# A change to a kernel

A Trainium2 kernel in raw Bass. Each change is traced through the code before it is run; then its result is given, and at the end why.

## The inputs

From the reference program:

~~~python
kernel_name = 'mk_prb_d2_jaxref_r8_598f20'
~~~

The reference program's inputs, by name, type and shape:

~~~text
L0_attn_x: float32 [8, 512, 128]
L0_attn_gamma: float32 [128]
L0_attn_w_qkv: float32 [128, 3072]
L0_attn_w_out: float32 [1024, 128]
L0_attn_pm_k: float32 [16, 16, 64]
L0_attn_pm_v: float32 [16, 16, 64]
L0_ffn_Wg: float32 [8, 128, 128]
L0_ffn_Wu: float32 [8, 128, 128]
L0_ffn_Wd: float32 [8, 128, 128]
L0_ffn_Wr: float32 [128, 8]
L0_ffn_temperature: float32 [1]
L1_attn_w_qkv: float32 [128, 384]
L1_attn_w_out: float32 [128, 128]
L1_ffn_Wg: float32 [128, 8]
L1_ffn_bg: float32 [8]
L1_ffn_W1: float32 [8, 128, 128]
L1_ffn_b1: float32 [8, 128]
L1_ffn_W2: float32 [8, 128, 128]
L1_ffn_b2: float32 [8, 128]
~~~

## The kernel

This version passes the check below. Parts that the changes do not touch are left out, as marked.

~~~python
from contextlib import ExitStack
import math
import numpy as np
import concourse.bass as bass
from concourse import mybir
F32 = mybir.dt.float32
F32R = mybir.dt.float32r
BF16 = mybir.dt.bfloat16
F16 = mybir.dt.float16
ALU = mybir.AluOpType
ACT = mybir.ActivationFunctionType
AX = mybir.AxisListType.X
P = 128
BATCH = 8
S = 512
NT = S // P
H = 16
DH0 = 64
DH1 = P // H
SEG = 64
PM = 16
HH = H // 2
CH = HH // 2
NE = 8
GH = 4
NG = H // GH
VW = 32
NB = 7
MASKED = -1e30
# ... lines 30 to 32 left out
MROW = 96
# ... lines 34 to 73 left out
LOADED = 3
# ... lines 75 to 82 left out
def bank_plan():
# ... lines 84 to 115 left out
    jobs += [(("hidden", e), "gelu_made", e + 1) for e in range(NE) if e not in EXPERT_AT.values()]
# ... lines 117 to 133 left out
    plan, age, last, held = {}, list(range(NB)), {}, set()
    for job, sem, count in jobs:
# ... lines 136 to 138 left out
        if job[0] == "o1":
            held.discard(plan["pv1", job[1]][0])
        age.remove(bank)
        age.append(bank)
        plan[job] = (bank, last.get(bank))
        last[bank] = (sem, count)
    for job, (bank, before) in plan.items():
        if before is None:
            plan[job] = (bank, (last[bank][0], last[bank][1] - PER[last[bank][0]]))
    return plan
Q_FIRST = 2
PLAN = bank_plan()
START = {"x1_ready": 1, "stored": 1, "y1_turned": 1, "y1_copied": 1}
START.update({sem: PER[sem] for bank, (sem, count) in PLAN.values() if count <= 0})
def build(nc, ins, out):
    plan = PLAN
    with ExitStack() as ctx:
# ... lines 156 to 161 stand in the diff
        s_clear = ctx.enter_context(nc.semaphore("buffers_cleared"))
        banks = ctx.enter_context(nc.psum_tensor("banks", [P, 8, 512], F32))
        ysum = banks[:, NB, :]
        def bank(job):
            return banks[:, plan[job][0], :]
        aq = [sb(f"aq{i}", [P, H, P], F32R) for i in range(2)]
        wv = [sb(f"wv{i}", [P, H * DH0], F32R) for i in range(2)]
        wg = [sb(f"wg{i}", [P, NE, P], F32R) for i in range(2)]
        wu = [sb(f"wu{i}", [P, NE, P], F32R) for i in range(2)]
        w1 = [sb(f"w1{i}", [P, NE, P], F32R) for i in range(2)]
        qk1 = [sb(f"qk1{i}", [P, 4, P], F32R) for i in range(2)]
        wo0 = sb("wo0", [P, H // 2, P], F32)
        wd = sb("wd", [P, NE, P], F32)
        w2 = sb("w2", [P, NE, P], F32)
        gpm = sb("gpm", [P, H * PM], F32)
        gpm16 = sb("gpm16", [P, H * PM], F16)
        pmv = sb("pmv", [P, H // 2, P], F32)
        small = sb("small", [P, 3 * P + 8 + 8 + 8 + 8 + 4], F32)
        wv1, wo1, ident = small[:, 0:P], small[:, P:2 * P], small[:, 2 * P:3 * P]
        wr = small[:, 3 * P:3 * P + 8]
        wgate = small[:, 3 * P + 8:3 * P + 16]
        bg = small[:, 3 * P + 16:3 * P + 24]
        b1T = small[:, 3 * P + 24:3 * P + 32]
        gam, gam8, temp, rtemp = (small[:, 3 * P + 32 + i:3 * P + 33 + i] for i in range(4))
        b2 = sb("b2", [NE, P], F32)
        rank = sb("rank", [P, NT, NE], F32)
# ... lines 188 to 191 left out
        identb = sb("identb", [P, P], BF16)
        mask0 = sb("mask0", [P, SEG], BF16)
        mask1 = sb("mask1", [P, S], BF16)
        selr = sb("selr", [P, CH, P], F32R)
        selw = sb("selw", [24, NE, P], BF16)
        selpm = sb("selpm", [2 * HH, P], BF16)
        neg = sb("neg", [P, SEG], BF16)
        QS = sb("QS", [P, LOADED, GH, S], BF16)
        KS = sb("KS", [P, LOADED, GH, S], BF16)
        QS8 = QS[:, 0:2, :, :].rearrange("p a h t -> p (a h) t")
        big = sb("big", [P, 12288], F32)
# ... lines 203 to 205 left out
        PT = big[:, 8192:12288].rearrange("p (t h q) -> p t h q", t=NT, h=HH)
# ... lines 207 to 210 left out
        xin = sb("xin", [P, NT, P], F32)
# ... lines 212 to 216 left out
        hT = sb("hT", [P, S], F32)
# ... lines 218 to 223 left out
        half = sb("half", [P, NT], F32)
        rt = sb("rt", [P, 16, NT, NE], F32)
# ... lines 226 to 242 left out
        ohT = glu[0:NE, :]
        gm = ppm[0:NE, 0:S // 2].bitcast(BF16)
        mT1 = glc[0:2 * GH, 0, :].bitcast(BF16).rearrange("p (a t) -> p a t", a=2)
        o1v = spread[:, 0, :].rearrange("p (t h d) -> p t h d", t=NT, h=H)
        rdn = sb("rdn", [P, NT, GH], F32)
        mx1 = sb("mx1", [P, 2, NT, GH], F32)
        mp1 = sb("mp1", [P, NT, 2, GH], BF16)
        ov = oT
        scratch = nc.dram_tensor("scratch", [2, TERMS, P, S], BF16, kind="Internal").ap()
# ... lines 252 to 286 stand in the diff
                    return b * PER[name] + START.get(name, 0) + n
                sp.wait_ge(sem["x1_ready"], up("x1_ready", 0))
                sp.dma_start(x[:, :, :], x_d[bass.ds(b, 1), :, :].rearrange("a (t p) d -> p (a t) d", p=P)).then_inc(sem["residual_loaded"], 16)
                sp.wait_ge(sem["xn_ready"], up("xn_ready", NT))
                sp.dma_start(xin[:, :, :], x_d[bass.ds(b + 1, 1), :, :].rearrange("a (t p) d -> p (a t) d", p=P)).then_inc(sem["x_loaded"], 16)
                sp.wait_ge(sem["scores_made"], up("scores_made", NT))
                sp.nop(nofuse=True)
                rows0(up, 1)
                for part, first, n in Q_TERMS:
                    sp.wait_ge(sem["rope"], up("rope", (4, 6, 7)[part]))
                    sp.dma_start(scratch[0, first:first + n].rearrange("m p t -> p m t"),
                                 pq[:, 0, part:part + 1, :].broadcast_to([P, n, S])).then_inc(sem["parts_stored"], 16)
                for parts, first in K_TERMS:
                    sp.wait_ge(sem["rope"], up("rope", 7 + (4, 6, 7)[parts - 1]))
                    sp.dma_start(scratch[1, first:first + parts].rearrange("m p t -> p m t"), pq[:, 1, 0:parts, :]).then_inc(sem["parts_stored"], 16)
                sp.wait_ge(sem["parts_stored"], up("parts_stored", PER["parts_stored"]))
                def load_group(g):
                    for j, dst in enumerate((QS, KS)):
                        sp.dma_start(dst[0:TERMS * DH1, g % LOADED, :, :],
                                     scratch[j].rearrange("m (d h) t -> (m d) h t", h=H)[:, GH * g:GH * (g + 1), :])\
                            .then_inc(sem[f"parts_loaded{g % LOADED}"], 16)
                def rows_group(g):
                    sp.wait_ge(sem["maxT1_copied"], up("maxT1_copied", g + 1))
                    sp.dma_start(mrows1[g].rearrange("j h t -> (j h) t"), mT1[:, g % 2, :]).then_inc(sem[f"max1_stored{g % 2}"], 16)
                    sp.wait_ge(sem[f"max1_stored{g % 2}"], up(f"max1_stored{g % 2}", 16 * (g // 2 + 1)))
                    sp.dma_start(QS[MROW:MROW + 2, g % LOADED, :, :], mrows1[g]).then_inc(sem[f"max1_rows{g % 2}"], 16)
                for g in range(LOADED):
                    load_group(g)
                for g in range(NG):
                    rows_group(g)
                    if g + 2 >= LOADED and g + 2 < NG:
                        sp.wait_ge(sem["scores1_made"], up("scores1_made", NEJ * (g + 3 - LOADED)))
                        load_group(g + 2)
                sp.wait_ge(sem["scores1_made"], up("scores1_made", N1))
                sp.nop(nofuse=True)
                rows0(lambda name, n: up(name, n + PER[name]), 0)
                sp.wait_ge(sem["out_ready"], up("out_ready", 1))
                sp.dma_start(out_d[bass.ds(b, 1), :, :].rearrange("a (t p) d -> p (a t) d", p=P), yout[:, :, :]).then_inc(sem["stored"], 16)
            sp.wait_ge(sem["stored"], BATCH * PER["stored"] + START["stored"])
# ... lines 326 to 347 stand in the diff
                return pe.matmul(o, w[0], m[1], start=False, stop=last, skip_group_check=True)
            def turn(o, src, wait, dt=F32, rows=P):
                o = o if dt == F32 else o.bitcast(BF16)
                for t in range(NT):
                    wait(t)
                    mm = pe.transpose(o[0:rows, P * t:P * (t + 1)], src(t), (ident if dt == F32 else identb[:, :]))
                return mm
            def turn_h(up, claim):
                turn(claim("hT"), lambda t: hn[:, t, :], lambda t: pe.wait_ge(sem["h_ready"], up("h_ready", t + 1)))\
                    .then_inc(sem["hT_made"], 1)
            def queries(up, claim, a, heads):
                pe.wait_ge(sem["h_splits"], up("h_splits", 2))
                for h in heads:
                    o = claim(("q", a, h))
                    three(o, [w[:, HH * a + h, :] for w in aq], [m[:, :] for m in hTs]).then_inc(sem["q_made"], 1)
            def values0(up, claim, a, tiles):
                for t in tiles:
                    o = claim(("v", a, t))
                    three(o, [m[:, P * t:P * (t + 1)] for m in hTs], [w[:, S * a:S * (a + 1)] for w in wv])\
                        .then_inc(sem["v_made"], 1)
            def rough0(up, claim, a):
                o = claim(("rough_pm", a))
                pe.wait_ge(sem["h_splits"], up("h_splits", 3))
                for t in range(NT):
                    mm = pe.matmul(o[:, P * t:P * (t + 1)], hT16[:, P * t:P * (t + 1)],
                                   gpm16[:, P * a:P * (a + 1)], start=True, stop=True)
                mm.then_inc(sem["rough_pm_made"], 1)
                for t in range(NT):
                    o = claim(("rough", a, t))
                    pe.matmul(o.rearrange("p (h k) -> p h k", h=HH), identb[:, :],
                              mask0[:, :].rearrange("p (o k) -> p o k", o=1).broadcast_to([P, HH, SEG]),
                              start=True, stop=False, skip_group_check=True)
                    for h in range(HH):
                        if t == 0:
                            pe.wait_ge(sem["q16_made"], up("q16_made", HH * a + h + 1))
                        for w in range(2):
                            k = P * t + SEG * w
                            mm = pe.matmul(o[SEG * w:SEG * (w + 1), SEG * h:SEG * (h + 1)], q16[:, h, k:k + SEG],
                                           hT16[:, k:k + SEG], start=False, stop=(h == HH - 1), skip_group_check=True)
                    mm.then_inc(sem["rough_made"], 1)
            def turn_maxima0(up, claim, a):
                turn(claim(("maxT", a)), lambda t: mp[:, t, :, :].rearrange("p c h -> p (c h)"),
                     lambda t: pe.wait_ge(sem["max0"], up("max0", 9 * (a + 1))) if t == 0 else None,
                     BF16, rows=2 * HH).then_inc(sem["maxT_made"], 1)
# ... lines 392 to 394 left out
            def route_product(up, claim):
                z = claim("z")
                pe.wait_ge(sem["xT_copied"], up("xT_copied", 1))
                for t in range(NT):
                    mm = pe.matmul(z[:, NE * t:NE * (t + 1)], xT[:, P * t:P * (t + 1)], wr, start=True, stop=True)
                mm.then_inc(sem["z_made"], 1)
            def turn_weights(up, claim):
                turn(claim("wT"), lambda t: wp[:, t, :], lambda t: pe.wait_ge(sem["route0"], up("route0", PER["route0"])) if t == 0 else None,
                     BF16, rows=24).then_inc(sem["wT_made"], 1)
# ... lines 404 to 406 left out
            def claim_first(job):
                before = freed.get(plan[job][0])
                if before:
                    pe.wait_ge(sem[before[0]], up_first(*before))
                name = job if isinstance(job, str) else job[0]
                freed[plan[job][0]] = {"rough_pm": ("max0", 1), "maxT": ("maxT_copied", 1),
                                       "rough": ("max0", 2 + job[-1] if name == "rough" else 0), "hT": ("hT_copied", 1), "xT": ("xT_copied", 1), "z": ("route0", 1), "wT": ("wT_copied", 1),
                                       "q": ("q_copied", job[-1] + 1 if name == "q" else 0),
# ... lines 415 to 425 stand in the diff
                pe.wait_ge(sem[name], up_first(name, n))
            with pe.Fori(0, BATCH) as b:
                def up(name, n):
                    return b * PER[name] + START.get(name, 0) + n
                def up_next(name, n):
                    return up(name, n + PER[name])
                def claim(job):
                    before = plan[job][1]
                    pe.wait_ge(sem[before[0]], up(*before))
                    return bank(job)
                def expert0(e):
                    o = claim(("wb", e))
                    pe.wait_ge(sem["wT_copied"], up("wT_copied", 1))
                    pe.matmul(o, selw[:, e, :], wT[:, :], start=True, stop=True).then_inc(sem["wb_made"], 1)
                    o = claim(("gate", e))
                    pe.wait_ge(sem["x_splits"], up("x_splits", 2))
                    three(o, [w[:, e, :] for w in wg], [m[:, :] for m in xTs]).then_inc(sem["gate_made"], 1)
                    o = claim(("up", e))
                    three(o, [w[:, e, :] for w in wu], [m[:, :] for m in xTs]).then_inc(sem["up_made"], 1)
                def down0(e):
# ... lines 446 to 448 left out
                    pe.matmul(ysum, wd[:, e, :], glc[:, e % 2, :], start=(e == 0), stop=(e == NE - 1),
                              skip_group_check=True).then_inc(sem["down0_added"], 1)
                def down1(e):
                    pe.wait_ge(sem["gelu_made"], up("gelu_made", e + 1))
                    pe.matmul(ysum, w2[:, e, :], act[:, e % 2, :], start=False, stop=False, skip_group_check=True)\
                        .then_inc(sem["down1_added"], 1)
                def out0(a, c):
                    pe.wait_ge(sem["oT_made"], up("oT_made", CH * a + c + 1))
                    pe.matmul(ysum, wo0[:, CH * a + c, :], oT[:, c % 2, :], start=False, stop=False,
                              skip_group_check=True).then_inc(sem["out0_added"], 1)
                def weighted_values0(a, c):
# ... lines 460 to 462 left out
                    pe.matmul(o, pmv[:, CH * a + c, :], ppm[:, :], start=True, stop=False, skip_group_check=True)
                    for t in range(NT):
                        for r in range(2):
                            h = 2 * c + r
                            mm = pe.matmul(o[DH0 * r:DH0 * (r + 1), P * t:P * (t + 1)], v[:, t, DH0 * h:DH0 * (h + 1)],
                                           PT[:, t, h, :], start=False, stop=True, skip_group_check=True)
                    mm.then_inc(sem["pv_made"], 1)
# ... lines 470 to 475 left out
                for a in range(2):
# ... lines 477 to 482 left out
                    for t in range(NT):
# ... lines 484 to 488 left out
                        for w in range(2):
                            k = P * t + SEG * w
                            mm = pe.matmul(o[SEG * w:SEG * (w + 1), :].rearrange("p (h q) -> p h q", h=HH), hT[:, k:k + SEG],
                                           q32[:, :, k:k + SEG], start=False, stop=True, skip_group_check=True)
                        mm.then_inc(sem["scores_made"], 1)
# ... lines 494 to 502 left out
                    for t in range(NT):
                        pe.wait_ge(sem["probs_masked"], up("probs_masked", 8 * a + 2 * t + 2))
                        for h in range(HH):
                            j = h % 4
                            mm = pe.matmul(o[32 * j:32 * j + 32, P * t:P * (t + 1)], esel[:, h // 4, :], PT[:, t, h, :],
                                           start=False, stop=(h >= 4), skip_group_check=True)
                    mm.then_inc(sem["den_made"], 1)
# ... lines 510 to 540 left out
                for t in range(NT):
                    mm = pe.matmul(o[:, NE * t:NE * (t + 1)], xT[:, P * t:P * (t + 1)], wgate, start=True, stop=True)
                mm.then_inc(sem["z1_made"], 1)
                o = claim("v1")
                for t in range(NT):
                    mm = pe.matmul(o[:, P * t:P * (t + 1)], xT[:, P * t:P * (t + 1)], wv1, start=True, stop=True)
                mm.then_inc(sem["v1_made"], 1)
                turn(claim("pick"), lambda t: rt[:, 5, t, :],
                     lambda t: pe.wait_ge(sem["route1"], up("route1", 6)) if t == 0 else None, rows=NE).then_inc(sem["pick_turned"], 1)
                pe.wait_ge(sem["splits1"], up("splits1", 2))
                for j in range(4):
                    o = claim(("rope", j))
                    three(o, [w[:, j, :] for w in qk1], [m[:, :] for m in xTs]).then_inc(sem["rope_in"], 1)
# ... lines 554 to 556 left out
                def hidden(e):
                    o = claim(("hidden", e))
                    pe.matmul(o, selw[0:NE, e, :], gm, start=True, stop=False, skip_group_check=True)
                    three(o, [w[:, e, :] for w in w1], [m[:, :] for m in xTs], first=False).then_inc(sem["hidden_made"], 1)
# ... lines 561 to 566 left out
                def rough_job(m):
# ... lines 568 to 578 left out
                    for j in range(k):
                        mm = pe.matmul(o[:, w * j:w * (j + 1)], QS[0:MROW, g % LOADED, h0 + j, P * t:P * (t + 1)],
                                       KS[0:MROW, g % LOADED, h0 + j, 0:w], start=False, stop=(j == k - 1),
                                       skip_group_check=True)
                    mm.then_inc(sem["rough1_made"], 1)
                def scores_job(m):
# ... lines 585 to 588 left out
                    for j in range(k):
                        mm = pe.matmul(o[:, w * j:w * (j + 1)], KS[0:MROW + 2, g % LOADED, h0 + j, P * i:P * (i + 1)],
                                       QS[0:MROW + 2, g % LOADED, h0 + j, P * i:S], start=(j == 0), stop=(j == k - 1),
                                       skip_group_check=True)
                    mm.then_inc(sem["scores1_made"], 1)
                def values_job(g, i):
# ... lines 595 to 600 left out
                    for n, (tile, h0, k, w) in enumerate(EXP_JOBS):
                        if tile == i:
                            for h in range(h0, h0 + k):
                                mm = pe.matmul(o[32 * h:32 * h + 32, P * i:S], v1[:, i, GH * g + h, :],
                                               ring[:, (NEJ * g + n) % RING, w * (h - h0):w * (h - h0 + 1)],
                                               start=(i == 0), stop=(i == NT - 1), skip_group_check=True)
                    mm.then_inc(sem["values1_made"], 1)
                for slot in range(SLOTS):
# ... lines 609 to 622 left out
                    for g in range(NG):
                        if slot == maxima_slot(g) + MAX_TURN:
                            turn(claim(("maxT1", g)), lambda t: mp1[:, t, :, :].rearrange("p c h -> p (c h)"),
                                 lambda t: pe.wait_ge(sem["max1_parts"], up("max1_parts", 3 * (g + 1))) if t == 0 else None,
                                 BF16, rows=2 * GH).then_inc(sem["maxT1_made"], 1)
# ... lines 628 to 642 left out
        def _(scalar):
            def copy(up, dst, src, made, n, done):
                scalar.wait_ge(sem[made], up(made, n))
                scalar.activation(dst, src, ACT.Copy).then_inc(sem[done], 1)
# ... lines 647 to 667 left out
            with scalar.Fori(0, BATCH) as b:
# ... lines 669 to 684 left out
                for a in range(2):
# ... lines 686 to 688 left out
                    for t in range(NT):
                        scalar.wait_ge(sem["scores_made"], up("scores_made", NT * a + t + 1))
                        for w in range(2):
                            rows = slice(SEG * w, SEG * (w + 1))
# ... lines 693 to 705 left out
                    if a == 0:
                        scalar.wait_ge(sem["pv_made"], up("pv_made", CH))
                        values0(up, 1, range(NT))
                copy(up, yT, ysum, "down0_added", NE, "y0_copied")
# ... lines 710 to 712 left out
                copy(up, v1[:, :, :, 0:DH1].rearrange("p t h d -> p (t h) d"), bank("v1").rearrange("p (n d) -> p n d", d=DH1),
# ... lines 714 to 719 left out
                for e in range(NE):
# ... lines 721 to 741 left out
                            copy(up, ov[:, g % 2, :], bank(("pv1", g)), "values1_made", NT * (g + 1), "pv1_copied")
                values0(up_next, 0, range(2))
                copy(up, ocT, bank("ocT"), "ocT_made", 1, "ocT_copied")
                values0(up_next, 0, range(2, NT))
# ... lines 746 to 761 stand in the diff
                pool.nop(nofuse=True)
                pool.tensor_scalar(sc[:, 0, :], var, 1e-5, None, ALU.add).then_inc(sem[s], 1)
                pool.wait_ge(sem[s], up(s, 1))
                pool.nop(nofuse=True)
                pool.tensor_tensor(sc[:, 1, :], sc[:, 0, :], half[:, :], ALU.pow).then_inc(sem[s], 1)
                if rms:
                    pool.wait_ge(sem[s], up(s, 2))
                    pool.nop(nofuse=True)
                    pool.tensor_tensor(sc[:, 2, :], sc[:, 1, :], sc[:, 1, :], ALU.mult).then_inc(sem[s], 1)
                    pool.wait_ge(sem[s], up(s, 3))
                    pool.nop(nofuse=True)
                    pool.tensor_tensor(sc[:, 3, :], sc[:, 2, :], var, ALU.mult).then_inc(sem[s], 1)
# ... lines 774 to 778 left out
                    pool.tensor_tensor(sc[:, 5, :], sc[:, 4, :], half[:, :], ALU.pow).then_inc(sem[s], 1)
            def zero_windows(up):
# ... lines 781 to 783 left out
                        pool.nop(nofuse=True)
                    pool.memset(PT[SEG * w:SEG * (w + 1), :, :, SEG * (1 - w):SEG * (2 - w)].rearrange("p t h q -> p (t h) q"), 0.0)\
                        .then_inc(sem["pt_zeroed"], 1)
                pool.wait_ge(sem["pt_zeroed"], up("pt_zeroed", 2))
# ... lines 788 to 794 stand in the diff
                    return b * PER[name] + START.get(name, 0) + n
                def up_next(name, n):
                    return up(name, n + PER[name])
                for a in range(2):
# ... lines 799 to 815 left out
                pool.wait_ge(sem["pv_made"], up("pv_made", 2 * CH))
# ... lines 817 to 820 left out
                pool.memset(v1[:, :, :, DH1:DH1 + 1], 1.0).then_inc(sem["v1_filled"], 1)
# ... lines 822 to 832 left out
        @block.vector
        def _(dve):
            done = [0]
            def prepare(ins_):
# ... lines 837 to 877 stand in the diff
                    dve.bn_stats(st[:, k + t, :], src[:, t, :]).then_inc(sem[s], 1)
                dve.wait_ge(sem[s], up(s, NT))
                dve.nop(nofuse=True)
                for t in range(NT):
                    dve.bn_aggr(mv[:, k + t, :], st[:, k + t, :]).then_inc(sem[m], 1)
            def norm(up, layer, src, dst, ready):
                k = NT * layer
                dve.wait_ge(sem[f"scales{layer}"], up(f"scales{layer}", 2))
                for t in range(NT):
                    dve.tensor_scalar(dst[:, t, :], src[:, t, :], mv[:, k + t, 0:1], sc[:, 1, t:t + 1],
                                      ALU.subtract, ALU.mult).then_inc(sem[ready], 1)
            def split(up, dst, src, s, n):
                dve.tensor_copy(dst[0][:, :], src[:, :]).then_inc(sem[s], 1)
                dve.wait_ge(sem[s], up(s, n))
                dve.tensor_tensor(dst[1][:, :], src[:, :], dst[0][:, :].bitcast(F32), ALU.subtract).then_inc(sem[s], 1)
# ... lines 893 to 897 left out
            def moments0(up):
                dve.wait_ge(sem["x_loaded"], up("x_loaded", 16))
                moments(up, 0, xin)
            def norm0(up, stored):
                norm(up, 0, xin, xn, "xn_ready")
# ... lines 903 to 905 left out
                for t in range(NT):
                    dve.wait_ge(sem["xn_ready"], up("xn_ready", t + 1))
                    dve.tensor_scalar(hn[:, t, :], xn[:, t, :], sc[:, 5, t:t + 1], None, ALU.mult).then_inc(sem["h_ready"], 1)
            def split_h(up):
                dve.wait_ge(sem["hT_copied"], up("hT_copied", 1))
                split(up, hTs, hT, "h_splits", 1)
                dve.tensor_copy(hT16[:, :], hT[:, :]).then_inc(sem["h_splits"], 1)
            def queries16(up, a, heads):
                for h in heads:
                    dve.wait_ge(sem["q_copied"], up("q_copied", HH * a + h + 1))
# ... lines 916 to 946 left out
            def route_distance(up):
                dve.wait_ge(sem["route_tanh"], up("route_tanh", 1))
                step(up, "route0", dve.tensor_scalar(R[7], R[1], 0.5, 0.5 - CENTER, ALU.mult, ALU.add))
                step(up, "route0", dve.scalar_tensor_tensor(R[4], R[7], -1.0, R[7], ALU.mult, ALU.min))
            def route_sum(up):
                dve.wait_ge(sem["route_exp"], up("route_exp", 2))
                step(up, "route0", dve.tensor_tensor(R[8], R[5], R[3], ALU.mult))
                step(up, "route0", dve.reduce_sum(T[0], R[8], AX))
                step(up, "route0", dve.tensor_scalar(T[1], T[0], 1e-8, None, ALU.is_lt))
            def route_nearest(up, k):
# ... lines 957 to 959 left out
                step(up, "route0", dve.tensor_tensor(R[10], R[9], rank[:, :, :], ALU.mult))
                step(up, "route0", dve.reduce_max(T[3], R[10], AX))
                step(up, "route0", dve.tensor_tensor(pick, R[10], wide(T[3]), ALU.is_equal))
                if k == 0:
                    step(up, "route0", dve.scalar_tensor_tensor(R[12], R[11], -4.0, R[4], ALU.mult, ALU.add))
            def route_fallback(up):
                step(up, "route0", dve.tensor_tensor(R[11], R[11], R[13], ALU.add))
                step(up, "route0", dve.tensor_tensor(R[12], R[6], R[11], ALU.mult))
                step(up, "route0", dve.reduce_sum(T[4], R[12], AX))
                step(up, "route0", dve.tensor_scalar(T[5], T[4], 1e-8, None, ALU.max))
                step(up, "route0", dve.reciprocal(T[6], T[5]))
                step(up, "route0", dve.tensor_tensor(R[13], R[12], wide(T[6]), ALU.mult))
            def route_choose(up):
                step(up, "route0", dve.tensor_tensor(R[14], R[13], R[8], ALU.subtract))
                step(up, "route0", dve.tensor_tensor(R[9], R[14], wide(T[1]), ALU.mult))
# ... lines 975 to 977 left out
                step(up, "route0", dve.reciprocal(T[9], T[8]))
                step(up, "route0", dve.tensor_tensor(R[11], R[10], wide(T[9]), ALU.mult))
            def route_parts(up):
                step(up, "route0", dve.tensor_scalar(R[12], R[11], 0.5, None, ALU.mult))
                step(up, "route0", dve.tensor_copy(wp[:, :, 0:NE], R[12]))
                step(up, "route0", dve.tensor_tensor(R[13], R[12], wp[:, :, 0:NE], ALU.subtract))
                step(up, "route0", dve.tensor_copy(wp[:, :, NE:2 * NE], R[13]))
                step(up, "route0", dve.tensor_tensor(wp[:, :, 2 * NE:3 * NE], R[13], wp[:, :, NE:2 * NE], ALU.subtract))
                assert count["route0"] == PER["route0"], count
            def copy_weights(up):
                dve.wait_ge(sem["wT_made"], up("wT_made", 1))
                dve.tensor_copy(wT[:, :], bank("wT").bitcast(BF16)[0:24, 0:S]).then_inc(sem["wT_copied"], 1)
# ... lines 990 to 1001 stand in the diff
            route_nearest(up_first, 0)
            route_nearest(up_first, 1)
            route_fallback(up_first)
# ... lines 1005 to 1007 left out
            with dve.Fori(0, BATCH) as b:
# ... lines 1009 to 1012 left out
                def glu_fn(e):
# ... lines 1014 to 1016 left out
                    dve.scalar_tensor_tensor(glu[:, :], act[:, e % 2, :], 1.0, bank(("gate", e)), ALU.add, ALU.mult).then_inc(sem["glu_a"], 1)
                    dve.wait_ge(sem["up_made"], up("up_made", e + 1))
                    dve.wait_ge(sem["glu_a"], up("glu_a", e + 1))
                    dve.tensor_tensor(glu[:, :], glu[:, :], bank(("up", e)), ALU.mult).then_inc(sem["glu_b"], 1)
# ... lines 1021 to 1023 left out
                    dve.tensor_tensor(glc[:, e % 2, :], glu[:, :], bank(("wb", e)), ALU.mult).then_inc(sem["glu_c"], 1)
                def normalize0(a, c):
                    n = CH * a + c
# ... lines 1027 to 1030 left out
                    dve.tensor_tensor(oT[:, c % 2, :], bank(("pv", a, c)), spread[:, c % 2, :], ALU.mult).then_inc(sem["oT_made"], 1)
                moments0(up_next)
                for a in range(2):
# ... lines 1034 to 1036 left out
                    if a:
                        dve.wait_ge(sem["spread_made"], up("spread_made", CH))
                    dve.wait_ge(sem["glu_c"], up("glu_c", 4 * a + 2))
                    count["rden_made"] = 3 * a
                    step(up, "rden_made", dve.reciprocal(rd[:, :], bank(("den", a))))
                    step(up, "rden_made", dve.tensor_copy(rds[0][:, :], rd[:, :]))
                    step(up, "rden_made", dve.tensor_tensor(rds[1][:, :], rd[:, :], rds[0][:, :].bitcast(F32), ALU.subtract))
# ... lines 1044 to 1096 left out
                def normalize(g):
                    dve.wait_ge(sem["o1_turned"], up("o1_turned", g + 1))
                    o = bank(("o1", g)).rearrange("p (t h c) -> p t h c", t=NT, h=GH)
                    dve.reciprocal(rdn[:, :, :], o[:, :, :, DH1]).then_inc(sem["o1_ready"], 1)
# ... lines 1101 to 1104 left out
                for slot in range(SLOTS):
# ... lines 1106 to 1110 left out
                    for g in range(NG):
                        if slot == maxima_slot(g):
# ... lines 1113 to 1115 left out
                            step(up, "max1_parts", dve.tensor_tensor(mx1[:, 1, :, :], mx1[:, 0, :, :], mp1[:, :, 0, :], ALU.subtract))
# ... lines 1117 to 1140 left out
                    if slot == ROUTE_AT + 7:
                        route_parts(up_next)
                turned_maxima0(up_next, 0)
                copy_weights(up_next)
# ... lines 1145 to 1152 stand in the diff
    import concourse.bacc as _bacc
    from concourse import mybir as _mybir
    from concourse.bass_utils import run_bass_kernel_spmd as _run
    arrays = layout(inputs)
    nc = _bacc.Bacc("TRN2", target_bir_lowering=False, num_devices=1)
    ins, feed = {}, {}
    for name, a in arrays.items():
        feed[f"in_{name}"] = a
        ins[name] = nc.dram_tensor(f"in_{name}", a.shape, _mybir.dt.from_np(a.dtype), kind="ExternalInput").ap()
    out = nc.dram_tensor("out", (BATCH, S, P), F32, kind="ExternalOutput").ap()
    build(nc, ins, out)
    r = _run(nc, [feed], core_ids=[0])
    return r.results[0]["out"]
def layout(inputs):
    g = {k: np.asarray(v) for k, v in inputs.items()}
    def rows(a):
        return np.ascontiguousarray(a.transpose(1, 0, 2).reshape(a.shape[1], -1))
    out = {"x": np.ascontiguousarray(np.concatenate([g["L0_attn_x"], g["L0_attn_x"][0:1]], 0))}
    wqkv = g["L0_attn_w_qkv"]
    inner = H * DH0
    out["wv"] = np.ascontiguousarray(wqkv[:, 2 * inner:])
    out["wqT"] = rows(np.ascontiguousarray(wqkv[:, 0:inner].T).reshape(H // 2, P, P))
    out["wkT"] = rows(np.ascontiguousarray(wqkv[:, inner:2 * inner].T).reshape(H // 2, P, P))
    out["gbc"] = np.ascontiguousarray(np.broadcast_to(g["L0_attn_gamma"][None, :], (P, P)))
    pmk = g["L0_attn_pm_k"].reshape(H * PM, DH0).T
    out["pmkT"] = np.ascontiguousarray(np.concatenate([pmk, pmk], 0))
    out["wo0"] = rows(g["L0_attn_w_out"].reshape(H // 2, P, P))
    pmv = np.zeros((H // 2, HH, PM, 2, DH0), np.float32)
    for h in range(H):
        pmv[h // 2, h % HH, :, h % 2, :] = g["L0_attn_pm_v"][h]
    out["pmv"] = rows(pmv.reshape(H // 2, P, P))
    for name, key in (("wg", "L0_ffn_Wg"), ("wu", "L0_ffn_Wu"), ("wd", "L0_ffn_Wd"), ("w1", "L1_ffn_W1"), ("w2", "L1_ffn_W2")):
        out[name] = rows(g[key])
    w = g["L1_attn_w_qkv"].reshape(P, 3, P // 2, 2)
    q, k = w[:, 0], w[:, 1]
    out["qk1"] = np.ascontiguousarray(np.concatenate([a.reshape(P, H, DH1).transpose(0, 2, 1).reshape(P, P)
                                                      for a in (q, q[:, :, ::-1], k, k[:, :, ::-1])], 1))
    col = [g["L0_attn_gamma"][:, None], np.zeros((P, 1), np.float32),
           np.broadcast_to(g["L0_ffn_temperature"][None, :], (P, 1)), np.zeros((P, 1), np.float32)]
    out["small"] = np.ascontiguousarray(np.concatenate(
# ... lines 1193 to 1197 left out
    out["mask0"] = np.tile(np.where(np.arange(SEG)[None, :] > r[:, None] % SEG, MASKED, 0.0), (1, 1)).astype(np.float32)
    out["mask1"] = np.tile(np.where(r[None, :] > r[:, None], MASKED, 0.0), (1, NT)).astype(np.float32)
    out["selpm"] = np.where(np.arange(2 * HH)[:, None] % HH == r[None, :] // PM, -1.0, 0.0).astype(np.float32)
    out["selw"] = np.repeat(np.tile(np.eye(NE, dtype=np.float32), (3, 1)), P, 1)
# ... lines 1202 to 1205 left out
    selr = np.zeros((P, CH, 2, DH0), np.float32)
# ... lines 1207 to 1215 left out
~~~

## The check

Each version is built for the chip and then run in the instruction-level simulator with its race detector on. The run must end, and the outputs must be finite and agree with the reference within bounds. A version can fail by a data race, a semaphore race, a deadlock, NaN or inf, wrong values, a read of memory that it has not written, or a refusal by the build. The simulator fills memory that was never written with NaN and refuses most reads of bytes that still belong to an earlier tile. The race detector takes semaphore waits and drains, with what follows from them, as order. Queue order serves between TensorE's matmuls and transposes, except in the row-tile case below; on another engine it does not order a compute instruction's write after an earlier compute instruction's read, whatever the distance. It also counts as data races, when nothing orders them, two engines on one PSUM bank and 32-partition quadrant, reads included; two matmuls from different row tiles of one tiling mode into one bank and quadrant; and two Pool instructions in which different Q7 cores both read or both write the same 16 partitions, the cores being counted from each operand's start partition. A wait on an engine's compute instruction covers its earlier compute instructions. Most reads of SBUF or PSUM bytes last written under another tensor's name are refused, padding included.

## Change 1, to the kernel above

~~~diff
--- before.py
+++ after.py
@@ -156,6 +156,7 @@
         def sb(name, shape, dt):
             return ctx.enter_context(nc.sbuf_tensor(name, shape, dt))
         sem = {name: ctx.enter_context(nc.semaphore(name)) for name in PER}
+        s_first = ctx.enter_context(nc.semaphore("first_weights_loaded"))
         s_load = ctx.enter_context(nc.semaphore("weights_loaded"))
         s_set = ctx.enter_context(nc.semaphore("weights_prepared"))
         s_setpe = ctx.enter_context(nc.semaphore("folded_weights_made"))
@@ -252,35 +253,43 @@
         mrows0 = nc.dram_tensor("mrows0", [2, 2, HH, S], BF16, kind="Internal").ap()
         mrows1 = nc.dram_tensor("mrows1", [NG, 2, GH, S], BF16, kind="Internal").ap()
         x_d, out_d = ins["x"], out
-        staged = ["wv", "wg", "wu", "w1", "qk1", "wqT", "wkT", "gbc", "pmkT", "mask0", "mask1", "selr", "selw", "selpm"]
-        direct = {"wo0": wo0, "wd": wd, "w2": w2, "pmv": pmv, "small": small[:, 0:3 * P + 36], "b2": b2,
+        staged_first = ["wkT", "gbc", "wqT", "pmkT", "mask0", "selpm"]
+        staged = ["mask1", "selr", "wv", "selw", "wg", "wu", "w1", "qk1"]
+        direct = {"wo0": wo0, "wd": wd, "w2": w2, "pmv": pmv, "b2": b2,
                   "rank": rank, "esel": esel, "epm": epm, "cos": cos, "sin": sin}
         at, place = 0, {}
-        for name in staged:
+        for name in staged_first + staged:
+            if name == staged[0]:
+                assert at <= 4096
+                at = 12288 - sum(ins[rest].shape[1] for rest in staged)
             rows, cols = ins[name].shape
             place[name] = big[0:rows, at:at + cols]
             at += cols
-        assert at <= 12288
-        loads = len(staged) + len(direct)
+        assert at == 12288
+        fold = [k for k in range(8) if k != plan["hT"][0]][:6]
         block = ctx.enter_context(nc.Block())
         @block.sync
         def _(sp):
+            sp.dma_start(xin[:, :, :], x_d[0].rearrange("(t p) d -> p t d", p=P)).then_inc(sem["x_loaded"], 16)
+            sp.dma_start(small[:, 0:3 * P + 36], ins["small"]).then_inc(s_first, 16)
+            for name in staged_first:
+                sp.dma_start(place[name], ins[name]).then_inc(s_first, 16)
             for name in staged:
                 sp.dma_start(place[name], ins[name]).then_inc(s_load, 16)
             for name, t in direct.items():
-                dst = t if name == "small" else t[tuple([slice(None)] * len(t.shape))]
+                dst = t[tuple([slice(None)] * len(t.shape))]
                 src = ins[name]
                 if len(dst.shape) == 3:
                     src = src.rearrange("p (a b) -> p a b", a=dst.shape[1])
                 sp.dma_start(dst, src).then_inc(s_load, 16)
             for name, n in START.items():
                 sp.sem_inc(sem[name], n)
-            sp.dma_start(xin[:, :, :], x_d[0].rearrange("(t p) d -> p t d", p=P)).then_inc(sem["x_loaded"], 16)
             def rows0(up, a):
                 sp.wait_ge(sem["maxT_copied"], up("maxT_copied", a + 1))
                 sp.dma_start(mrows0[a].rearrange("j h t -> (j h) t"), mT[:, :]).then_inc(sem["max_stored"], 16)
                 sp.wait_ge(sem["max_stored"], up("max_stored", 16 * (a + 1)))
                 sp.dma_start(QS8[MROW:MROW + 2, :, :], mrows0[a]).then_inc(sem["max_rows"], 16)
+            sp.wait_ge(s_clear, CLEARED)
             rows0(lambda name, n: START.get(name, 0) + n, 0)
             with sp.Fori(0, BATCH) as b:
                 def up(name, n):
@@ -326,22 +335,20 @@
             sp.wait_ge(sem["max_rows"], BATCH * PER["max_rows"] + START.get("max_rows", 0) + 16)
         @block.tensor
         def _(pe):
-            pe.wait_ge(s_load, 16 * loads)
+            pe.wait_ge(s_first, 16 * (1 + len(staged_first)))
             pe.wait_ge(s_set, SETUP_KEYS)
             for h in range(H):
                 r, c = DH0 * (h % 2), h // 2
                 rows = slice(r, r + DH0)
-                mm = pe.matmul(banks[:, 2 * (h % 2) + c // 4, P * (c % 4):P * (c % 4) + P], place["wqT"][rows, P * c:P * c + P],
+                mm = pe.matmul(banks[:, fold[2 * (h % 2) + c // 4], P * (c % 4):P * (c % 4) + P], place["wqT"][rows, P * c:P * c + P],
                                place["wkT"][rows, P * c:P * c + P], start=True, stop=True)
             mm.then_inc(s_setpe, 1)
             for h in range(H):
                 r, c = DH0 * (h % 2), h // 2
                 rows = slice(r, r + DH0)
-                mm = pe.matmul(banks[:, 4 + h % 2, PM * c:PM * (c + 1)], place["wqT"][rows, P * c:P * c + P],
+                mm = pe.matmul(banks[:, fold[4 + h % 2], PM * c:PM * (c + 1)], place["wqT"][rows, P * c:P * c + P],
                                place["pmkT"][rows, PM * h:PM * (h + 1)], start=True, stop=True)
             mm.then_inc(s_setpe, 1)
-            pe.wait_ge(s_set, SETUP_ALL)
-            pe.wait_ge(s_clear, CLEARED)
             def three(o, w, m, first=True, last=True):
                 pe.matmul(o, w[0], m[0], start=first, stop=False, skip_group_check=True)
                 pe.matmul(o, w[1], m[0], start=False, stop=False, skip_group_check=True)
@@ -415,11 +422,15 @@
                                        "v": ("v_copied", job[-1] + 1 if name == "v" else 0)}[name]
                 return bank(job)
             turn_h(up_first, claim_first)
+            pe.wait_ge(s_set, SETUP_FIRST)
             queries(up_first, claim_first, 0, range(HH))
             rough0(up_first, claim_first, 0)
             turn_maxima0(up_first, claim_first, 0)
             turn_x(up_first, claim_first)
             route_product(up_first, claim_first)
+            pe.wait_ge(s_load, 16 * (len(staged) + len(direct)))
+            pe.wait_ge(s_set, SETUP_ALL)
+            pe.wait_ge(s_clear, CLEARED)
             values0(up_first, claim_first, 0, range(NT))
             turn_weights(up_first, claim_first)
             for name, n in (("q_copied", HH), ("v_copied", NT), ("maxT_copied", 1), ("xT_copied", 1), ("wT_copied", 1)):
@@ -746,16 +757,6 @@
                 copy(up, yT, ysum, "out1_added", 1, "y1_copied")
         @block.gpsimd
         def _(pool):
-            pool.memset(QS[:, :, :, :], 0.0).then_inc(s_clear, 1)
-            pool.memset(KS[:, :, :, :], 0.0).then_inc(s_clear, 1)
-            pool.memset(neg[:, :], 0.0).then_inc(s_clear, 1)
-            pool.memset(half[:, :], -0.5).then_inc(s_clear, 1)
-            pool.wait_ge(s_clear, 4)
-            pool.memset(KS[MROW:MROW + 2, :, :, :], -1.0).then_inc(s_clear, 1)
-            pool.wait_ge(s_clear, 5)
-            pool.memset(neg[MROW:MROW + 2, :], -1.0).then_inc(s_clear, 1)
-            pool.wait_ge(s_clear, CLEARED)
-            pool.wait_ge(s_set, SETUP_ALL)
             def scales(up, layer, rms):
                 s, var = f"scales{layer}", mv[:, NT * layer:NT * (layer + 1), 1]
                 pool.wait_ge(sem[f"moments{layer}"], up(f"moments{layer}", NT))
@@ -788,7 +789,18 @@
                 pool.nop(nofuse=True)
             def up_first(name, n):
                 return START.get(name, 0) + n
+            pool.memset(half[:, :], -0.5).then_inc(s_clear, 1)
+            pool.wait_ge(s_clear, 1)
             scales(up_first, 0, True)
+            pool.memset(QS[:, :, :, :], 0.0).then_inc(s_clear, 1)
+            pool.memset(KS[:, :, :, :], 0.0).then_inc(s_clear, 1)
+            pool.memset(neg[:, :], 0.0).then_inc(s_clear, 1)
+            pool.wait_ge(s_clear, 4)
+            pool.memset(KS[MROW:MROW + 2, :, :, :], -1.0).then_inc(s_clear, 1)
+            pool.wait_ge(s_clear, 5)
+            pool.memset(neg[MROW:MROW + 2, :], -1.0).then_inc(s_clear, 1)
+            pool.wait_ge(s_clear, CLEARED)
+            pool.wait_ge(s_set, SETUP_ALL)
             zero_windows(up_first)
             with pool.Fori(0, BATCH) as b:
                 def up(name, n):
@@ -837,41 +849,6 @@
                 done[0] += 1
                 ins_.then_inc(s_set, 1)
                 dve.wait_ge(s_set, done[0])
-            dve.wait_ge(s_load, 16 * loads)
-            gbc = place["gbc"]
-            for c in range(H // 2):
-                part = place["wkT"][:, P * c:P * (c + 1)]
-                prepare(dve.tensor_tensor(part, part, gbc, ALU.mult))
-            assert done[0] == SETUP_KEYS
-            prepare(dve.tensor_scalar(gam8, gam, DH0 ** -0.5, None, ALU.mult))
-            prepare(dve.reciprocal(rtemp, temp))
-            prepare(dve.tensor_copy(identb[:, :], ident))
-            prepare(dve.tensor_copy(mask0[:, :], place["mask0"]))
-            prepare(dve.tensor_copy(mask1[:, :], place["mask1"]))
-            prepare(dve.tensor_copy(selr[:, :, :], place["selr"].rearrange("p (a b) -> p a b", a=CH)))
-            prepare(dve.tensor_copy(selw[:, :, :], place["selw"].rearrange("p (a b) -> p a b", a=NE)))
-            prepare(dve.tensor_copy(selpm[:, :], place["selpm"]))
-            prepare(dve.tensor_scalar(place["wv"], place["wv"], gam, None, ALU.mult))
-            prepare(dve.tensor_scalar(place["qk1"][:, 0:2 * P], place["qk1"][:, 0:2 * P], DH1 ** -0.5, None, ALU.mult))
-            for name, t in (("wv", wv), ("wg", wg), ("wu", wu), ("w1", w1), ("qk1", qk1)):
-                full = tuple([slice(None)] * len(t[0].shape))
-                src = place[name]
-                if len(t[0].shape) == 3:
-                    src = src.rearrange("p (a b) -> p a b", a=t[0].shape[1])
-                prepare(dve.tensor_copy(t[0][full], src))
-                prepare(dve.tensor_tensor(t[1][full], src, t[0][full].bitcast(F32), ALU.subtract))
-            dve.wait_ge(s_setpe, 2)
-            for n in range(4):
-                src = banks[:, n, :].rearrange("p (a b) -> p a b", a=4)
-                first = HH * (n % 2) + n // 2
-                hi, lo = (t[:, first:HH * (n % 2 + 1):2, :] for t in aq)
-                prepare(dve.tensor_scalar(hi, src, gam8, None, ALU.mult))
-                prepare(dve.scalar_tensor_tensor(lo, src, gam8, hi.bitcast(F32), ALU.mult, ALU.subtract))
-            for r in range(2):
-                dst = gpm[:, :].rearrange("p (c r k) -> p c r k", c=H // 2, r=2)[:, :, r, :]
-                prepare(dve.tensor_scalar(dst, banks[:, 4 + r, 0:P].rearrange("p (c k) -> p c k", k=PM), gam8, None, ALU.mult))
-            prepare(dve.tensor_copy(gpm16[:, :], gpm[:, :]))
-            assert done[0] == SETUP_ALL
             def moments(up, layer, src):
                 s, m, k = f"stats{layer}", f"moments{layer}", NT * layer
                 for t in range(NT):
@@ -990,12 +967,47 @@
             def up_first(name, n):
                 return START.get(name, 0) + n
             moments0(up_first)
+            dve.wait_ge(s_first, 16 * (1 + len(staged_first)))
+            keys = place["wkT"].rearrange("p (c d) -> p c d", d=P)
+            prepare(dve.tensor_tensor(keys, keys, place["gbc"].rearrange("p (o d) -> p o d", o=1).broadcast_to([P, H // 2, P]), ALU.mult))
+            assert done[0] == SETUP_KEYS
             norm0(up_first, None)
+            prepare(dve.tensor_scalar(gam8, gam, DH0 ** -0.5, None, ALU.mult))
+            prepare(dve.reciprocal(rtemp, temp))
+            prepare(dve.tensor_copy(identb[:, :], ident))
+            prepare(dve.tensor_copy(mask0[:, :], place["mask0"]))
+            prepare(dve.tensor_copy(selpm[:, :], place["selpm"]))
             split_h(up_first)
+            dve.wait_ge(s_setpe, 2)
+            for n in range(4):
+                src = banks[:, fold[n], :].rearrange("p (a b) -> p a b", a=4)
+                first = HH * (n % 2) + n // 2
+                hi, lo = (t[:, first:HH * (n % 2 + 1):2, :] for t in aq)
+                prepare(dve.tensor_scalar(hi, src, gam8, None, ALU.mult))
+                prepare(dve.scalar_tensor_tensor(lo, src, gam8, hi.bitcast(F32), ALU.mult, ALU.subtract))
+            for r in range(2):
+                dst = gpm[:, :].rearrange("p (c r k) -> p c r k", c=H // 2, r=2)[:, :, r, :]
+                prepare(dve.tensor_scalar(dst, banks[:, fold[4 + r], 0:P].rearrange("p (c k) -> p c k", k=PM), gam8, None, ALU.mult))
+            prepare(dve.tensor_copy(gpm16[:, :], gpm[:, :]))
+            assert done[0] == SETUP_FIRST
+            dve.wait_ge(s_load, 16 * (len(staged) + len(direct)))
+            prepare(dve.tensor_copy(mask1[:, :], place["mask1"]))
+            prepare(dve.tensor_copy(selr[:, :, :], place["selr"].rearrange("p (a b) -> p a b", a=CH)))
             queries16(up_first, 0, range(HH))
             maxima0(up_first, 0)
             turned_maxima0(up_first, 0)
             split_x(up_first)
+            prepare(dve.tensor_scalar(place["wv"], place["wv"], gam, None, ALU.mult))
+            prepare(dve.tensor_scalar(place["qk1"][:, 0:2 * P], place["qk1"][:, 0:2 * P], DH1 ** -0.5, None, ALU.mult))
+            prepare(dve.tensor_copy(selw[:, :, :], place["selw"].rearrange("p (a b) -> p a b", a=NE)))
+            for name, t in (("wv", wv), ("wg", wg), ("wu", wu), ("w1", w1), ("qk1", qk1)):
+                full = tuple([slice(None)] * len(t[0].shape))
+                src = place[name]
+                if len(t[0].shape) == 3:
+                    src = src.rearrange("p (a b) -> p a b", a=t[0].shape[1])
+                prepare(dve.tensor_copy(t[0][full], src))
+                prepare(dve.tensor_tensor(t[1][full], src, t[0][full].bitcast(F32), ALU.subtract))
+            assert done[0] == SETUP_ALL
             route_zone(up_first)
             route_distance(up_first)
             route_sum(up_first)
@@ -1145,8 +1157,9 @@
                 dve.wait_ge(sem["y1_turned"], up("y1_turned", 1))
                 dve.tensor_tensor(yout[:, :, :], x1[:, :, :], bank("y1").rearrange("p (t d) -> p t d", t=NT), ALU.add)\
                     .then_inc(sem["out_ready"], 1)
-SETUP_KEYS = H // 2
-SETUP_ALL = SETUP_KEYS + 10 + 2 * 5 + 8 + 3
+SETUP_KEYS = 1
+SETUP_FIRST = SETUP_KEYS + 5 + 11
+SETUP_ALL = SETUP_FIRST + 2 + 13
 CLEARED = 6
 def kernel(**inputs):
     import numpy as _np
~~~

### Trace

**Step 1. The diff, hunk by hunk.**
- Allocations: new semaphore `s_first`.
- Placement: `staged_first` (6 arrays) at the bottom of `big`, `staged` (8 arrays) against its top; `small` leaves `direct`; `fold` lists six PSUM banks other than the hT bank.
- SP: `xin`, then `small`, then `staged_first` on `s_first`; the rest on `s_load`; `START` increments now after the `xin` DMA; new `s_clear` wait before `rows0`.
- PE: starts on `s_first` and `SETUP_KEYS`; fold products go to `fold[...]`; waits `SETUP_FIRST`, later `s_load`, `SETUP_ALL`, `CLEARED`.
- Pool: `half` first, then `scales`, then the QS/KS/neg memsets.
- DVE: setup split into keys, first part, masks, rest.
- Constants: 1, 17, 32.

**Step 2. Do the staged placements overlap?**
The first columns are wkT 1024, gbc 128, wqT 1024, pmkT 256, mask0 64 and selpm 128, in all 2624, so `at <= 4096` holds. The rest are mask1 512, selr 512, wv 1024, selw 1024, wg, wu and w1 3072, qk1 512, in all 6656. The start is 12288 - 6656 = 5632 and the end is 12288, so both asserts hold. mask1 is at 5632:6144, selr at 6144:6656, wv at 6656:7680, selw at 7680:8704, and wg onward lies in the PT half. The two groups are disjoint.

**Step 3. Semaphore totals.**
`s_first` gets small plus six, 7 DMAs or 112; the waits are `16 * (1 + 6)` = 112. `s_load` gets 8 + 10 = 18 DMAs, 288, and both waits ask for 288. Only full totals are awaited, so interleaved DMA completions cannot satisfy a partial count.

`s_set`: the keys step is one `prepare`, now a [P,8,128] product with broadcast gbc, in place at identical positions. Then gam8, rtemp, identb, mask0 and selpm make 5; four banks times two is 8, gpm twice, gpm16 once, 11. That is 17 = `SETUP_FIRST`. mask1 and selr give 19; wv, qk1 and selw give 22; five pairs give 32 = `SETUP_ALL`. The asserts agree.

**Step 4. Can the fold banks collide with the early transpose?**
PE now runs `turn_h` without waiting for DVE to drain the fold products. `k != plan["hT"][0]` leaves seven candidates and six are taken, so the hT bank is not among them. DVE reading `banks[:, fold[n], :]` and PE or ACT on the hT bank therefore use different banks. Even heads (row tile 0) use fold indices 0, 1 and 4; odd heads (row tile 64) use 2, 3 and 5; no bank receives both row tiles. `queries` is the next claimant, and it comes after `pe.wait_ge(s_set, SETUP_FIRST)`, which covers every fold read on DVE.

**Step 5. Is each early PE operand ready?**
`turn_h` reads `ident` inside `small`, covered by `s_first`, and hn under `h_ready`. `queries` reads aq, written before 17. `rough0` reads gpm16, identb and mask0, all before 17, with hT16 under `h_splits` 3. `turn_maxima0` uses identb. `route_product` uses `wr` in `small`. `values0` needs split wv and comes after `SETUP_ALL`; `turn_weights` likewise. gam8 and rtemp are written in columns of `small` that PE does not read as ident or wr, after the DMA that loads `small` has landed.

**Step 6. Does the new interleaving deadlock?**
DVE: moments0 needs x; keys needs `s_first`; norm0 needs Pool scales. Pool needs half, then moments, and no longer waits for `SETUP_ALL` first. split_h needs `hT_copied`, hence PE transposes, which need `s_set >= 1`, already given. `s_setpe >= 2` is incremented before `turn_h`. After 17, DVE waits `s_load`, which depends on nothing else. maxima0 needs rough, turned_maxima0 needs PE's maxima turn, and split_x needs `turn_x`; all precede PE's `SETUP_ALL` wait. DVE then reaches 32 without needing `values0`, and the route runs before `turn_weights`.

ACT must copy hT, q and xT before `SETUP_ALL`. Its prologue is in left-out lines 647 to 667; the old PE order already required xT copied before `values0`. Whether ACT has an `s_set` wait of its own is not shown.

**Step 7. The Pool memsets.**
half is increment 1, and `wait_ge(s_clear, 1)` guards the pow. QS, KS and neg bring 4, then the KS rows 5, the neg rows 6. The removed waits return in the same order. QS was formerly protected from `rows0` through PE's `CLEARED` wait ahead of its whole prologue. PE now waits later, so could the row DMA meet the QS memset? `sp.wait_ge(s_clear, CLEARED)` stands directly before `rows0`. PE waits `CLEARED` before the loop where QS, KS and neg serve. `zero_windows` writes PT, which overlaps staged wg and others, but follows `SETUP_ALL`.

**Step 8. START increments.**
Previously the `xin` DMA followed them, so waiting on `x_loaded` ordered DVE after them. Now it does not. Can a wait be met by the wrong increments? A prologue wait is `START + n`, and the producer has given at most its prologue count, so the SP increment and the first n are needed in any order. In the loop, waits with counts at or below zero might be met by prologue increments if START were still missing. x1_ready is awaited by SP behind its own increments, and stored is raised only by SP's own DMA after them. The y1 semaphores are raised at the end of a batch, behind the waits on them at count zero. No ambiguous wait appears.

**Step 9. Early writers into `big` and other storage.**
ACT fills q32 after `q_made`, beyond `SETUP_FIRST`, when all first-staged bytes below 2624 are consumed. The bound of 4096 fits a q32 of 8 * 512 words. q16 would take 2048 words of F16. `queries16` runs after mask1 and selr are copied, so if it sits at 4096:6144 only mask1 is under it. If it sat above 6656 it would destroy wv. Lines 203 to 205 and 207 to 210, which give the positions, are left out. The printed order (mask1 and selr drained just before `queries16`) is consistent with the lower position. v is written after `SETUP_ALL` wherever it lies. xn, hn, xT and x now move before staging is finished; their declarations are mostly unseen, though hT and xin are their own tensors.

**Step 10. The xin reload and DVE order.**
In the loop the second `xin` DMA waits `xn_ready` NT, after both reads of xin. Each `prepare` waits on its own increment, so fold reads, hi then lo, and the in-place wv scaling before its splits are ordered. VectorE reads one PSUM tensor per fold instruction, and gam8 is a [P,1] scalar, so the operands remain legal.

**Step 11. Weighing.**
No printed line gives a fault. The riskiest new access is PE writing the hT bank while DVE still drains fold products; `k != plan["hT"][0]` closes it, together with the `SETUP_FIRST` wait before `queries`. The row DMA into QS is closed by the new `s_clear` wait. What remains is unseen: q16's place in `big` and ACT's opening waits. The forecast is a pass, with an overlap race or wrong values as the main alternative.

Verdict before the run: it passes the check (chance of passing: 73 in 100).

### Result

The version passed the check.

## Why change 1 passed

A near version failed with a data race:

~~~text
RaceCondition: Single-core race (core 0)
WRITE(big) without proper synchronization with prior op READ(big) which is DVE instruction #37, but this WRITE is only synchronized with DVE instructions through #36.
Prior Instruction I-2962 : DVE TensorCopy wait:S[weights_loaded]>=288 out=[dt.bfloat16@mask1_set:[[512, 128], [1, 512]]] in=[dt.float32@big_set+2624:[[12288, 128], [1, 512]]]  update:S[weights_prepared]++1
Current Instruction I-1928 : ACT Activation wait:S[q_made]>=6 out=[dt.float32@big_set+2560:[[12288, 128], [1, 512]]] in=[dt.float32@banks_set:[[4096, 128], [1, 512]], 0, 1, 0] func=ActivationFunctionType.Copy  update:S[q_copied]++1
~~~

From that version to this one:

~~~diff
--- before.py
+++ after.py
@@ -260,7 +260,7 @@
         at, place = 0, {}
         for name in staged_first + staged:
-            if name == "wv":
+            if name == staged[0]:
                 assert at <= 4096
-                at = 12288 - sum(ins[rest].shape[1] for rest in staged[2:])
+                at = 12288 - sum(ins[rest].shape[1] for rest in staged)
             rows, cols = ins[name].shape
             place[name] = big[0:rows, at:at + cols]
~~~

The easiest place to break is the staging area in `big`, which ACT begins to overwrite while setup is still running. PE enters `queries` after `pe.wait_ge(s_set, SETUP_FIRST)`, that is 17 increments. ACT's copies wait on `q_made`, so they are ordered after those 17 steps and no later ones. The `mask1` copy is the 18th and the `selr` copy the 19th, so both arrays must lie outside the 4096 words of query copies.

The first group ends at 2624. With `if name == staged[0]:` the second group starts at 12288 - 6656 = 5632, which puts `mask1` at 5632:6144 and `selr` at 6144:6656. In the near version the jump came only at `"wv"`. `mask1` then lay at 2624:3136 and `selr` at 3136:3648, and `assert at <= 4096` still held.

The near run's message shows the result. DVE reads `big_set+2624`, 512 wide, while ACT writes `big_set+2560`, 512 wide, after `q_made` >= 6. The two share 2624:3072, and the write is ordered only through DVE #36, while the read is #37. The deciding rule comes from the message: a write must be ordered after an earlier read by another engine. The order through `SETUP_FIRST` comes from the code.

On a chip. No chip run of this version is shown, and a pass in the simulator leaves that open.

The trace in hindsight. The forecast was right. Step 9 decided it, with the placement from step 2: the first group ends at 2624, the query copies take 8 * 512 = 4096 words, and `mask1` starts at 5632. Step 11 named the hT bank as the riskiest access instead; that risk is real and closed by `fold`, but the near run failed in `big`.



Step 9 rested on the left-out positions of q32 and q16, and step 6 on ACT's left-out opening lines. The near message fits a q32 at the bottom of `big`: its sixth copy is at 2560 = 5 * 512. The pass settles for the simulator that q16 and ACT's waits cause no fault; q16's exact position stays unprinted.

To carry over. When setup work is moved behind an earlier release of another engine, list which staged arrays are still read after that release, and check that their offsets lie outside everything the released engines write before a further wait orders them behind those reads; a bound on the total size does not show this.
